# A change to a kernel

A Trainium2 kernel in raw Bass for eight cores. Each change is traced through the code before it is run; then its result is given, and at the end why.

## The inputs

From the reference program:

~~~python
kernel_name = 'mk_decoder_postln_d2_seqx_r8_97d042'
~~~

The reference program's inputs, by name, type and shape, before any split over the cores:

~~~text
x: float32 [32, 100, 256]
ctx_512: float32 [32, 1444, 64]
L0_attn_Wq: float32 [256, 256]
L0_attn_bq: float32 [256]
L0_attn_Wk: float32 [256, 256]
L0_attn_bk: float32 [256]
L0_attn_Wv: float32 [256, 256]
L0_attn_bv: float32 [256]
L0_attn_Wo: float32 [256, 256]
L0_attn_bo: float32 [256]
L0_xattn_Wq: float32 [256, 256]
L0_xattn_Wkv_expand: float32 [512, 64]
L0_xattn_Wout: float32 [256, 256]
L0_ffn_W1: float32 [1024, 256]
L0_ffn_W2: float32 [256, 1024]
L1_attn_w_norm: float32 [256]
L1_attn_w_qkv: float32 [384, 256]
L1_attn_w_out: float32 [256, 256]
L1_xattn_Wq: float32 [2048, 256]
L1_xattn_w_kc_q: float32 [16, 128, 192]
L1_xattn_w_kc_kv: float32 [16, 128, 64]
L1_xattn_W_qr: float32 [16, 192, 64]
L1_xattn_W_kr: float32 [16, 64, 64]
L1_xattn_Wo: float32 [256, 2048]
L1_ffn_w_gate: float32 [1024, 256]
L1_ffn_w_up: float32 [1024, 256]
L1_ffn_w_down: float32 [256, 1024]
~~~

## The kernel

This version passes the check below. Parts that the changes do not touch are left out, as marked.

~~~python
from contextlib import ExitStack
import numpy as np
import concourse.bass as bass
from concourse import mybir
F32 = mybir.dt.float32
F16 = mybir.dt.float16
BF16 = mybir.dt.bfloat16
ALU = mybir.AluOpType
ACT = mybir.ActivationFunctionType
AX = mybir.AxisListType
P = 128
CORES = 8
BY_BATCH = ("x", "ctx_512")
SLOTS = 4
HALF = SLOTS // 2
D = 256
DC = D // P
FF = 1024
FC = FF // P
LAT = 64
# ... lines 21 to 28 left out
EPS = 1e-5
MAGIC = 12582912.0
QMAX, QMIN = 32767.0, -32768.0
ACT_SCALE = 0.1
PART1 = 4 * HD1
NEG = -1.0e30
HPB = 4
VROWS = P // HPB
SUM_ROW = HD0
NPIECE = 3
WSCALE = 64.0
UH = 4
UNITS = HX // UH
PAIRS = NCH // 2
# ... lines 43 to 71 stand in the diff
            taken += 1
LATE = [stage for group in GROUPS[len(GROUPS) - LAG:] for stage in group]
def chunk_keys(c):
    return KP if c < LASTK else KP - 1
def chunk_at(c):
    return c * KP if c < LASTK else LASTK * KP + (c - LASTK) * (KP - 1)
def shape_constants(T):
    ident = np.eye(P, dtype=np.float32)
    causal = np.where(np.tril(np.ones((T, T), bool)), 0.0, NEG).astype(np.float32)
    def heads_of_rows(width):
        return (np.arange(P)[:, None] // width == np.arange(P // width)[None, :]).astype(np.float32)
# ... lines 83 to 102 left out
def decoder_kernel(nc, a):
    B, T, _ = a["x"].shape
# ... lines 105 to 107 left out
    with ExitStack() as ctx:
        def sb(name, shape, dt=F32):
            return ctx.enter_context(nc.sbuf_tensor(name, shape, dt))
        sems = {}
        def sem(name):
            if name not in sems:
                sems[name] = ctx.enter_context(nc.semaphore(name))
            return sems[name]
# ... lines 116 to 119 left out
        ones = sb("ones", [P, P])
# ... lines 121 to 136 left out
        w_a0 = {k: w_a0_all[:, n] for n, k in enumerate(("Wq", "Wk", "Wv", "Wo"))}
# ... lines 138 to 142 left out
        w_f0a = sb("f0_W1", [P, DC, FF])
        w_f0b = sb("f0_W2", [P, FC, D])
        w_norm = sb("w_norm_sb", [T, D])
        NQKV = (H1 + 2 * KV1) * HD1
        w_qkv_i = sb("w_qkv_i", [P, DC, NQKV], BF16)
        w_out_i = sb("w_out_i", [P, DC, D], BF16)
        w_f1g, w_f1d = w_f0a, w_f0b
# ... lines 150 to 154 left out
        def per_pair(name, shape, dt=F32):
            rooms = [sb(f"{name}{n}", [shape[0], HALF, *shape[1:]], dt) for n in range(SLOTS // HALF)]
            return rooms, [rooms[j // HALF][:, j % HALF] for j in range(SLOTS)]
# ... lines 158 to 179 left out
        hid_pair, hid = per_pair("hid", [P, FC, T])
        hid_room = [b[:].rearrange("p f t -> p (f t)") for b in hid]
        w_room = out_w[:].rearrange("p h e -> p (h e)")
        w_qkv, w_out = [w_room[:, at:at + DC * width].rearrange("p (c e) -> p c e", c=DC)
                        for at, width in ((0, NQKV), (DC * NQKV, D))]
        quant = per_slot("quant", [T, D], BF16)
        quantT = per_slot("quantT", [P, DC, T], BF16)
        qkv = [b[0:T, 0:NQKV] for b in hid_room]
        rot = [b[0:T, NQKV:NQKV + (H1 + KV1) * HD1] for b in hid_room]
# ... lines 189 to 195 left out
        normed = attn
# ... lines 197 to 218 left out
        wstat = sb("wstat", [P, 8])
        wtmp = fhid[:].rearrange("p s q -> p (s q)")[:, 0:DC * NQKV].rearrange("p (c e) -> p c e", c=DC)
        room = [prob_ring[:, 2 * i:2 * i + 2, :, :].rearrange("p i s q -> p (i s q)") for i in range(2)]
        used = [0]
        def part(rows, *shape):
            n = int(np.prod(shape))
            at = used[0]
            used[0] += n
            views = [r[0:rows, at:at + n] for r in room]
# ... lines 228 to 239 left out
        psum = ctx.enter_context(nc.psum_tensor("psum", [P, 8, 512], F32))
# ... lines 241 to 244 left out
        front_bank = [psum[:, b, :] for b in (0, 5, 6, 7)]
# ... lines 246 to 254 left out
                    (w_out, a["L1_attn_w_out"].rearrange("(c p) e -> p c e", p=P))]
        x0_loads = [(w_x0kv, a["L0_xattn_Wkv_expand"]),
                    (w_x0q, a["L0_xattn_Wq"].rearrange("(c p) e -> p c e", p=P)),
                    (w_x0o, a["L0_xattn_Wout"].rearrange("(c p) e -> p c e", p=P))]
        f0_loads = [(w_f0a, a["L0_ffn_W1"].rearrange("(c p) e -> p c e", p=P)),
                    (w_f0b, a["L0_ffn_W2"].rearrange("(c p) e -> p c e", p=P))]
        rotary_loads = [(cosx, a["cosx"]), (sinx, a["sinx"]), (cos1, a["cos1"]), (sin1, a["sin1"]),
                        (w_norm, a["L1_attn_w_norm"].to_broadcast([T, D]))]
        gate_up_loads = [(w[:, c, :], a[name].rearrange("(c p) e -> p c e", p=P)[:, c, :])
                         for w, name in ((w_f1g, "L1_ffn_w_gate"), (w_f1u, "L1_ffn_w_up")) for c in range(DC)]
        late_loads = [(w_f1d[:], a["L1_ffn_w_down"].rearrange("(c p) e -> p c e", p=P))]
# ... lines 266 to 272 stand in the diff
                       and (stage in PREP_STAGES or stage[0] == "a1" and stage[2] in ("scores", "turn"))]
        assert len(prep_points) == 3 * HX
        PREPARE = {point: n for n, point in enumerate(prep_points)}
        SPLITS = 2 * DC * 2
        SPLIT_IN = {(("a1", r, "scores"), SLOTS - 1): r for r in range(H1 // HPB)}
        assert len(SPLIT_IN) == SPLITS
        def split_piece(n):
            which, c, half = n // (2 * DC), n // 2 % DC, n % 2
            lo, hi = half * FF // 2, (half + 1) * FF // 2
            return [w_f1s[which][low][:, c, lo:hi] for low in range(2)] + [(w_f1g, w_f1u)[which][:, c, lo:hi]]
        LATE_AFTER = 2
        def half_sem(name, j):
            return sem(f"{name}_{'ab'[j // HALF]}")
        def need(eng, name, j, r=0, R=1):
            eng.wait_ge(sem(name), j * R + r + 1)
# ... lines 288 to 291 left out
        def need_round(eng, name, j, r, R):
            eng.wait_ge(half_sem(name, j), r * HALF + j % HALF + 1)
        FILL = {"x0_pause": 1, "oT1": 1, "ln3": 1, "normed": 2, "quant_x": 3, "quant_xT": 1, "qkv1": 1, "rope": 2, "low1": 3,
                "qT1": 1, "kT1": 1, "kT1_pause": 4, "quant_o": 3, "out_a1": 2}
# ... lines 296 to 300 left out
        def early_bank(n):
            return psum[:, EARLY_BANKS[n % len(EARLY_BANKS)], :]
        NORMS = ("ln1", "ln2", "ln3", "ln4")
        XNORMS = ("ln5", "final")
        def need_nth(eng, name, j, tag, tags):
            if tags is XNORMS:
                eng.wait_ge(sem(name), norm_order.index((tag, j, 0)) + 1)
            else:
                eng.wait_ge(half_sem(name, j), tags.index(tag) * HALF + j % HALF + 1)
        def norm_sem(name, j):
            return sem(name) if name.startswith("xnorm") else half_sem(name, j)
# ... lines 312 to 340 left out
        def unit_items(g):
# ... lines 342 to 361 left out
            if g in ROTATE_STEPS:
                items.append(("rotate", 0, HALF * 4 + ROTATE_STEPS.index(g)))
# ... lines 364 to 367 left out
        def opening():
            late = [[("front", j, stage) for stage in LATE] for j in range(HALF, SLOTS)]
# ... lines 370 to 382 left out
        numbers = {x: n for n, x in enumerate(x for x in ITEMS if x[0] in USES and x[:2] != ("turn", 0))}
        BY_ACT = ("row",)
        act_count = {x: n + 1 for n, x in enumerate(x for x in numbers if x[0] in BY_ACT)}
        dve_count = {x: n + 1 for n, x in enumerate(x for x in numbers if x[0] not in BY_ACT)}
# ... lines 387 to 392 left out
        before, last_in, bank_of, first_use = {}, {}, {}, {}
# ... lines 394 to 396 left out
        before[FIRST_QUERY], first_use[FIRST_QUERY], bank_of[FIRST_QUERY] = [], [], SCORE[:1]
        for at, item in enumerate(ITEMS):
            if item == FIRST_QUERY:
                continue
            if item in numbers and item not in bank_of or item[0] in BEGINS:
                free = [b for b in WORK if b != held and (at > switch or b not in LATE_BANKS)]
# ... lines 403 to 411 left out
        def work_bank(item):
            banks = bank_of[item]
            return psum[:, banks[0]:banks[-1] + 1, :] if len(banks) > 1 else psum[:, banks[0], :]
        @block.sync
        def _(sp):
# ... lines 417 to 435 left out
            load(f0_loads, "f0_weights")
# ... lines 437 to 444 left out
            for h in range(2, HX):
                load_head(h)
                n = h - LATE_AFTER
                if n == 0:
                    for j in (HALF - 1, SLOTS - 1):
                        need(sp, "out_f0", j)
# ... lines 451 to 455 left out
            for j in range(1, SLOTS):
                need_round(sp, "a1_scores", j, H1 // HPB - 1, H1 // HPB)
# ... lines 458 to 473 left out
        def _(pe):
            def mm(out, lhsT, rhs, start=True, stop=True):
                return nc.tensor.matmul(out, lhsT, rhs, start=start, stop=stop)
            pe.wait_ge(sem("constants_set"), 1)
            filler = ones[:].bitcast(BF16)
            def warm(n):
                for _ in range(2 * n):
                    mm(psum[:, ACC, 0:2 * P], filler[:, 0:P], filler)
            warm(WARM)
            pe.wait_ge(sem("x_in"), 48)
            def fill(n):
                for _ in range(2 * n):
                    mm(psum[:, ACC, 0:2 * P], ident_b[:], filler)
            def prepare_head(n):
                h, third = divmod(n, 3)
                i = h % 2
                if third == 0:
                    pe.wait_ge(sem(f"head_weights{i}"), 16 * 3 * (h // 2 + 1))
                    for c in range(2):
                        last = mm(psum[0:QH, 1, c * LAT:(c + 1) * LAT], qrT_h[i][:, c * QH:(c + 1) * QH], krT_h[i])
                    last.then_inc(sem("qrkr"), 1)
                elif third == 1:
                    pe.wait_ge(sem("qrkr_sb"), h + 1)
                    for c in range(2):
                        last = mm(psum[0:KX, 1, 2 * LAT:3 * LAT], kcqT_h[i][:, c, :], qrkr[i][:, c, :], c == 0, c == 1)
                    last.then_inc(sem("cqk"), 1)
                else:
                    if h >= 1:
                        pe.wait_ge(sem("head_stored"), h)
                    if i == 0:
                        pe.wait_ge(sem("head_weights1"), 16 * 3 * (h // 2 + 1))
                        for n in range(2):
                            mm(psum[n * LAT:(n + 1) * LAT, 3, 0:D], kckv_h[n], woT_h[n])
                    pe.wait_ge(sem("cqk_sb"), h + 1)
                    for c in range(DC):
                        last = mm(psum[:, 3, D + c * LAT:D + (c + 1) * LAT], wq_h[i][:, c * P:(c + 1) * P], cqk[i])
# ... lines 510 to 515 left out
            def project(out, lhsT, rhs, chunks):
                for c in range(chunks):
                    last = mm(out, lhsT[:, c, :], rhs[:, c, :], c == 0, c == chunks - 1)
                return last
            def pair_major(out, w, pair, cols):
                for n, m in enumerate(cols):
                    for c in range(DC):
                        last = mm(out[:, n * HALF * T:(n + 1) * HALF * T], w[:, c, m * P:(m + 1) * P], xT_pair[pair][:, :, c, :],
                                  c == 0, c == DC - 1)
                return last
            def split_product(out, w, src):
                terms = [(c, low_w, low_x) for c in range(DC) for low_w, low_x in ((0, 0), (0, 1), (1, 0))]
                for n, (c, low_w, low_x) in enumerate(terms):
                    last = mm(out, w[low_w][c], src[:, c, low_x * T:(low_x + 1) * T], n == 0, n == len(terms) - 1)
                return last
            def attention_round(j, stage):
                tag, r, half = stage
                heads, groups, hd, picks = (H0, H0, HD0, picks0) if tag == "x0" else (H1, KV1, HD1, picks1)
                R = heads // HPB
                bank = front_bank[j]
                if half == "scores":
                    if r == 0:
                        need(pe, *(("x0_qT", j // HALF) if tag == "x0" else ("kT1_sb", j)))
                        need(pe, tag + "_v", j)
                    else:
                        need_round(pe, tag + "_outT", j, r - 1, R)
                    need_round(pe, tag + "_kblock", j, r, R)
                    mm(bank[0:T, 0:HPB * T], ident_b[0:T, 0:T], mask[:], True, False)
                    if tag == "x0":
                        last = mm(bank[0:T, 0:HPB * T], qT[j][:, r // (P // HD0 // HPB), :],
                                  kblock[j][:, r % 2, :, :], False, True)
                    else:
                        last = mm(bank[0:T, 0:HPB * T], qpartsT[j][:, r, :], kblock1[j][:, r % 2, :, :], False, True)
                    last.then_inc(half_sem(tag + "_scores", j), 1)
                elif half == "values":
                    need_round(pe, tag + "_exp", j, r, R)
                    if r > 0:
                        need_round(pe, tag + "_kept", j, r - 1, R)
                    for h in range(HPB):
                        last = mm(bank[h * VROWS:(h + 1) * VROWS, PVC:PVC + T], vaug[j][:, (r * HPB + h) * groups // heads, :],
                                  probsT[j][:, h, :])
                    last.then_inc(half_sem(tag + "_values", j), 1)
                else:
                    if half == "turn":
                        need_round(pe, tag + "_shifted", j, r, R)
# ... lines 561 to 563 left out
                    if r > 0:
                        need_round(pe, tag + "_outT", j, r - 1, R)
                        last = mm(bank[0:T, PVC:PVC + HPB * (hd + 1)], outT[j], picks[:].rearrange("p h d -> p (h d)"))
                    last.then_inc(half_sem(tag + "_turned", j), 1)
            def front(j, stage):
# ... lines 569 to 571 left out
                elif stage == "xT0":
                    mm(bank[0:LAT, DC * T:(DC + 1) * T], ctx_head[:, j, :], ident[0:T, 0:T])
                    flip(bank, xf[j]).then_inc(sem("xT0"), 1)
                elif stage == "qk0":
# ... lines 576 to 579 left out
                    pair_major(bank, w_a0["Wk" if j % HALF else "Wq"], j // HALF, range(DC)).then_inc(sem("qk0"), 1)
                elif stage == "v0":
                    if j % HALF == 0:
                        need(pe, "exp_relu", j)
                        pe.wait_ge(sem("a0_more"), 16 * len(a0_more_loads))
                        pair_major(bank, w_a0["Wv"], j // HALF, range(DC)).then_inc(sem("v0"), 1)
                elif stage == "kv_x0":
                    pe.wait_ge(sem("phi_v"), (j // HALF + 1) * DC)
                    pe.wait_ge(sem("x0_weights"), 16 * len(x0_loads))
                    for m in range(DC):
                        mm(bank[:, m * T:(m + 1) * T], w_x0kv[:, m * P:(m + 1) * P], ctx_headT[j][:])
                    mm(bank[0:T, DC * T:DC * T + D], ctx_headT[j][:], w_x0kv[:, D:2 * D]).then_inc(sem("kv_x0"), 1)
                elif stage == "out_a0":
                    need(pe, "context0", j)
                    need(pe, "x0_v", j)
                    mm(bank[0:T, 0:D], ones[0:1, 0:T], bo[0:1, :], True, False)
                    for c in range(DC):
                        last = mm(bank[0:T, 0:D], kv0[j][:, c, :], w_a0["Wo"][:, c, :], False, c == DC - 1)
# ... lines 598 to 601 left out
                elif stage == "q_x0":
                    if j % HALF == 0:
                        need(pe, "xT1_sb", j | 1)
                        pe.wait_ge(sem("tables"), 16 * len(table_loads))
                        pair_major(bank, w_x0q, j // HALF, range(DC)).then_inc(sem("q_x0"), 1)
                elif stage == "oT1":
                    need_round(pe, "x0_attn", j, H0 // HPB - 1, H0 // HPB)
                    flip(bank, attn[j]).then_inc(sem("oT1"), 1)
                elif stage == "out_x0":
                    need(pe, "oT1_sb", j)
                    project(bank[0:T, 0:D], xT[j], w_x0o, DC).then_inc(sem("out_x0"), 1)
# ... lines 613 to 627 stand in the diff
                elif stage == "quant_xT":
                    need(pe, "quant_x", j)
                    flip(bank.bitcast(BF16), quant[j], BF16).then_inc(sem("quant_xT"), 1)
                elif stage == "qkv1":
                    need(pe, "quant_xT_sb", j)
                    project(bank[0:T, 0:NQKV], quantT[j], w_qkv_i, DC).then_inc(sem("qkv1"), 1)
                elif stage in ("qT1", "kT1"):
                    need(pe, "low1", j)
                    if stage == "kT1":
                        need(pe, "qT1_sb", j)
# ... lines 638 to 648 left out
            def project_heads(out, j, first, end):
                released(pe, ("sums", j * UNITS + end * UNITS // (HX // 2) - 1, 0))
                for h in range(first, end):
                    last = mm(out[0:T, 0:D], ctxn[h // UH][:, h % UH * T:(h % UH + 1) * T], out_w[:, h, :],
                              h == 0, h == HX // 2 - 1)
                return last
            def project_down(out, j, first, end):
                pe.wait_ge(sem("late_weights"), 16 * len(late_loads))
                for c in range(first, end):
                    if c == first or c % HPB == 0:
                        released(pe, ("up", j, c // HPB))
                    last = mm(out[0:T, 0:D], fhid[:, c // HPB, c % HPB * T:(c % HPB + 1) * T], w_f1d[:, c, :],
                              c == 0, c == FC - 1)
                return last
            def turn_keys(out, j, k):
                for c in range(k * CPIECE, (k + 1) * CPIECE):
                    K, at = chunk_keys(c), chunk_at(c) - chunk_at(k * CPIECE)
                    last = nc.tensor.transpose(out[0:LAT, at:at + K], key[j][0:K, c, :], ident[0:K, 0:K])
# ... lines 667 to 678 left out
            def score_chunk(n):
# ... lines 680 to 691 left out
                K, at = chunk_keys(c), chunk_at(c)
                out = psum[0:K, SCORE[n % len(SCORE)], 0:UQ]
                mm(out, keyT_hi[j][:, at:at + K], q_hl[U % 3][:], True, False)
                mm(out, keyT_lo[j][:, at:at + K], q_hm[U % 3][:], False, True).then_inc(sem("chunk_scores"), 1)
            def value_pair(g):
# ... lines 697 to 700 left out
                for s in range(2):
                    c = 2 * p + s
                    K = chunk_keys(c)
                    for half in range(2):
                        last = mm(psum[half * LAT:(half + 1) * LAT, ACC, 0:HU], key[U // UNITS][0:K, c, :],
                                  prob[g % 4][0:K, s, half * HU:(half + 1) * HU], c == 0, c == NCH - 1)
                last.then_inc(sem("pairs_used"), 1)
            def walk(items):
                for item in items:
# ... lines 710 to 755 left out
                    elif what == "max":
# ... lines 757 to 763 left out
                        for s, q in enumerate((q_hl, q_odd)):
                            rows = slice(s * LAT, (s + 1) * LAT)
                            last = mm(out[0:T, s, 0:hi - lo], q[i % 3][rows, heads * T:(heads + 1) * T], keyT_hi[j][rows, lo:hi])
# ... lines 767 to 769 left out
                    elif what == "row":
                        pe.wait_ge(sem("umax"), (i + 1))
                        for h in range(UH):
                            last = mm(out[LAT:LAT + 1, h * T:(h + 1) * T], umax[:, h:h + 1], ident_m[0:T, 0:T])
                        last.then_inc(sem("work_ready"), 1)
                    elif what == "sums":
# ... lines 776 to 782 left out
                        for n, part_of in enumerate(parts):
                            K = KP if n < 2 else chunk_keys(NCH - 1)
                            for half in range(2):
                                last = mm(out[half * LAT:(half + 1) * LAT, 0:HU], ones[0:K, 0:LAT],
                                          part_of[0:K, half * HU:(half + 1) * HU], n == 0, n == len(parts) - 1)
# ... lines 788 to 791 left out
                        need(pe, "ln5", i)
                        flip(out, y[i]).then_inc(sem("work_ready"), 1)
                    elif what in ("gate", "up"):
                        released(pe, ("flip", i, 0))
                        pe.wait_ge(sem("w_split"), SPLITS)
                        for n in range(HPB):
                            m = k * HPB + n
                            last = split_product(out[:, n * T:(n + 1) * T],
                                                 [[w[:, c, m * P:(m + 1) * P] for c in range(DC)] for w in w_f1s[what == "up"]],
                                                 xTf)
                        last.then_inc(sem("work_ready"), 1)
# ... lines 803 to 809 stand in the diff
                fill(FILL.get(stage, 0))
                if (stage, j) in PREPARE:
                    prepare_head(PREPARE[stage, j])
                if (stage, j) in EARLY_KEYS:
                    early_keys(EARLY_KEYS[stage, j])
            walk(ITEMS)
        @block.scalar
        def _(act):
            def run(out, in_, func=ACT.Copy, **kw):
                return nc.scalar.activation(out, in_, func, **kw)
            def measure_weights():
                act.wait_ge(sem("a1_weights"), 16 * len(a1_loads))
                run(wtmp, w_qkv[:], ACT.Abs, accum_out=wstat[:, 0:1]).then_inc(sem("wabs_qkv"), 1)
                act.wait_ge(sem("wabs_qkv"), 1)
                run(wtmp[:, :, 0:D], w_out[:], ACT.Abs, accum_out=wstat[:, 1:2]).then_inc(sem("wabs"), 1)
            def prepare_head(n):
                h, third = divmod(n, 3)
                i = h % 2
                if third == 0:
                    act.wait_ge(sem("qrkr"), h + 1)
                    run(qrkr[i].rearrange("p c d -> p (c d)"), psum[0:QH, 1, 0:2 * LAT]).then_inc(sem("qrkr_sb"), 1)
                elif third == 1:
                    act.wait_ge(sem("cqk"), h + 1)
                    run(cqk[i], psum[:, 1, 2 * LAT:3 * LAT]).then_inc(sem("cqk_sb"), 1)
                else:
# ... lines 835 to 837 left out
                    if i == 0:
                        run(out_w[:, h // 2, :], psum[:, 3, 0:D])
                    run(score_w[:, 0, :, h, :], psum[:, 3, D:D + DC * LAT].rearrange("p (c d) -> p c d", c=DC), scale=WSCALE)\
# ... lines 841 to 843 left out
            def front(j, stage):
                bank = front_bank[j]
                if isinstance(stage, tuple):
                    tag, r, half = stage
                    R, hd = (H0 // HPB, HD0) if tag == "x0" else (H1 // HPB, HD1)
                    if half == "values":
                        need_round(act, tag + "_values", j, r, R)
                        run(outT[j], bank[:, PVC:PVC + T]).then_inc(half_sem(tag + "_outT", j), 1)
                    elif half != "scores":
                        need_round(act, tag + "_turned", j, r, R + 1)
                        if half == "turn":
                            run(probsT[j][:], bank[0:T, 0:HPB * T].rearrange("p (h t) -> p h t", h=HPB), ACT.Exp,
                                scale=hd ** -0.5).then_inc(half_sem(tag + "_exp", j), 1)
                        if r > 1:
                            need_round(act, tag + "_attn", j, r - 2, R)
                        if r > 0:
                            run(out_raw[j][:, 0:HPB * (hd + 1)], bank[0:T, PVC:PVC + HPB * (hd + 1)])\
                                .then_inc(half_sem(tag + "_kept", j), 1)
                elif stage in ("xT0", "xT1", "oT1", "xT2"):
# ... lines 863 to 866 left out
                elif stage == "qk0":
                    need(act, "qk0", j)
                    pair, n = divmod(j, HALF)
                    for c in range(DC):
                        z = bank[:, c * HALF * T:(c + 1) * HALF * T].rearrange("p (s t) -> p s t", s=HALF)
                        run(expq_pair[pair][:, :, n, c, :], z, ACT.Exp, bias=b_a0[:, n, c:c + 1])
                        last = run(reluq_pair[pair][:, :, n, c, :], z, ACT.Relu, bias=b_a0[:, n, c:c + 1])
                    last.then_inc(sem("exp_relu"), 1)
                elif stage == "kv_x0":
                    need(act, "kv_x0", j)
                    act.wait_ge(sem("tables_set"), 1)
                    run(kT0[j][:], two(bank)).then_inc(sem("kT0"), 1)
                    run(vaug[j][:, :, 0:HD0], bank[0:T, DC * T:DC * T + D].rearrange("p (h d) -> p h d", h=H0))\
                        .then_inc(sem("x0_v"), 1)
                elif stage == "q_x0":
                    if j % HALF == 0:
# ... lines 883 to 889 stand in the diff
                            run(hid[i][:], hid[i][:], ACT.Gelu_apprx_tanh).then_inc(sem("gelu"), 1)
                elif stage == "normed":
                    need(act, "ln3", j)
                    run(normed[j][:], xf[j][:], ACT.Square, accum_out=stat[j][:, 10:11]).then_inc(sem("squares"), 1)
                elif stage in ("quant_xT", "quant_oT"):
                    need(act, stage, j)
                    run(quantT[j][:], two(bank.bitcast(BF16))).then_inc(sem(stage + "_sb"), 1)
                elif stage == "rope":
                    need(act, "rotated", j)
                    q = rot[j][:, 0:H1 * HD1].rearrange("t (h d) -> t h d", d=HD1)
# ... lines 900 to 904 left out
                elif stage == "qT1":
                    need(act, "qT1", j)
# ... lines 907 to 924 left out
            def exp_chunk(n):
# ... lines 926 to 930 left out
                K = chunk_keys(n % NCH)
                run(prob[g % 4][0:K, s, :], psum[0:K, SCORE[n % len(SCORE)], 0:UQ], ACT.Exp).then_inc(sem("chunk_exp"), 1)
            def walk(items):
                for item in items:
# ... lines 935 to 939 left out
                    elif what == "context":
# ... lines 941 to 944 left out
                        run(ctxn[u // 2][:, u % 2 * HU:(u % 2 + 1) * HU], psum[:, ACC, 0:HU]).then_inc(sem("context_copied"), 1)
# ... lines 946 to 970 left out
            for stage, j in front_order():
                if (stage, j) == (ROUND_AT, 0):
# ... lines 973 to 977 left out
                    early_keys(EARLY_KEYS[stage, j])
                if (stage, j) in SPLIT_IN:
                    split_high(SPLIT_IN[stage, j])
            walk(ITEMS)
        @block.vector
        def _(dve):
            V = nc.vector
            dve.wait_ge(sem("x_in"), 48)
            dve.wait_ge(sem("tables"), 16 * len(table_loads))
            V.tensor_copy(ident_b[:], ident[:])
# ... lines 988 to 998 stand in the diff
                dve.wait_ge(sem("wscale"), 3)
                dve.wait_ge(sem("wabs"), 1)
                for n, (w, wi, width) in enumerate(((w_qkv, w_qkv_i, NQKV), (w_out, w_out_i, D))):
                    t = wtmp[:, :, 0:width]
                    V.tensor_scalar(t, w[:], wstat[:, 4 + n:5 + n], MAGIC, ALU.mult, ALU.add).then_inc(sem("wround"), 1)
                    dve.wait_ge(sem("wround"), 3 * n + 1)
                    V.tensor_scalar(t, t, MAGIC, -1.0, ALU.subtract, ALU.max).then_inc(sem("wround"), 1)
                    dve.wait_ge(sem("wround"), 3 * n + 2)
                    V.tensor_scalar(wi[:], t, 1.0, None, ALU.min).then_inc(sem("wround"), 1)
                    dve.wait_ge(sem("wround"), 3 * n + 3)
# ... lines 1009 to 1012 left out
            def normalise(j, tag, tags, name, out, t, st):
                need_nth(dve, name + "_rstd", j, tag, tags)
                V.tensor_scalar(out[:], t[:], st[:, 6:7], st[:, 9:10], ALU.subtract, ALU.mult).then_inc(sem(tag), 1)
            def residual(j, ready, tag):
                need(dve, ready, j)
                V.tensor_tensor(xf[j][:], front_bank[j][0:T, 0:D], xf[j][:], ALU.add).then_inc(sem("vector_step"), 1)
                after_step(dve, "vector_step")
                variance(j, tag, NORMS, "norm", xf[j], stat[j])
            def attention_round(j, stage):
                tag, r, half = stage
                heads, hd = (H0, HD0) if tag == "x0" else (H1, HD1)
                R = heads // HPB
                bank = front_bank[j]
                raw = bank[0:T, 0:HPB * T].rearrange("p (h t) -> p h t", h=HPB)
                if half == "scores":
                    need_round(dve, tag + "_scores", j, r, R)
                    V.tensor_reduce(rowmax[j][:], raw, AX.X, ALU.max).then_inc(sem("vector_step"), 1)
                    after_step(dve, "vector_step")
                    V.tensor_tensor(scores[j][:], raw, rowmax[j][:].unsqueeze(2).broadcast_to([T, HPB, T]),
                                    ALU.subtract).then_inc(half_sem(tag + "_shifted", j), 1)
                elif half != "turn" and r > 0:
                    need_round(dve, tag + "_kept", j, r - 1, R)
# ... lines 1035 to 1038 left out
                    at = (r - 1) * HPB * hd
                    V.tensor_tensor(attn[j][:, at:at + HPB * hd].rearrange("p (h d) -> p h d", h=HPB),
                                    sums[:, :, 0:hd], rs.unsqueeze(2).broadcast_to([T, HPB, hd]), ALU.mult)\
                        .then_inc(half_sem(tag + "_attn", j), 1)
            def quantise(pair, src, col, tag):
# ... lines 1044 to 1048 left out
                V.tensor_scalar(both[:, :, 3:4], both[:, :, 0:1], EPS, None, ALU.max).then_inc(sem("vector_step"), 1)
                after_step(dve, "vector_step")
                V.reciprocal(both[:, :, 4:5], both[:, :, 3:4]).then_inc(sem("vector_step"), 1)
                V.tensor_scalar(both[:, :, 11:12], both[:, :, 3:4], wstat[0:T, col:col + 1], None, ALU.mult)
                after_step(dve, "vector_step")
                V.tensor_scalar(both[:, :, 5:6], both[:, :, 4:5], 127.0, None, ALU.mult).then_inc(sem("vector_step"), 1)
                after_step(dve, "vector_step")
                for j in pair:
                    rounded = V.tensor_scalar(src[j][:], src[j][:], stat[j][:, 5:6], MAGIC, ALU.mult, ALU.add)
                rounded.then_inc(sem("vector_step"), 1)
                after_step(dve, "vector_step")
                for j in pair:
                    V.tensor_scalar(quant[j][:], src[j][:], MAGIC, 127.0, ALU.subtract, ALU.min).then_inc(sem(tag), 1)
            def front(j, stage):
# ... lines 1063 to 1065 left out
                elif stage == "qk0":
                    need(dve, "exp_relu", j)
                    pair, n = divmod(j, HALF)
                    both = reluq_pair[pair][:, :, n]
                    V.scalar_tensor_tensor(out=both, in0=expq_pair[pair][:, :, n], scalar=1.0, in1=both,
                                           op0=ALU.min, op1=ALU.add).then_inc(sem("phi"), 1)
                elif stage == "v0":
                    pair = j // HALF
                    if j % HALF == 0:
                        need(dve, "v0", pair)
                        need(dve, "phi", j | 1)
                        for c in range(DC):
                            V.scalar_tensor_tensor(out=kv0_pair[pair][:, :, c, :], scalar=b_a0[:, 2, c:c + 1],
                                                   in0=bank[:, c * HALF * T:(c + 1) * HALF * T].rearrange("p (s t) -> p s t", s=HALF),
                                                   in1=reluq_pair[pair][:, :, 1, c, :],
                                                   op0=ALU.add, op1=ALU.mult).then_inc(sem("phi_v"), 1)
                        dve.wait_ge(sem("phi_v"), (pair + 1) * DC)
                    for c in range(DC):
                        last = V.tensor_tensor_scan(expq[j][:, 0, c, :], ones[:, 0:T], kv0[j][:, c, :], 0.0,
                                                    ALU.mult, ALU.add)
                    last.then_inc(sem("vector_step"), 1)
                    after_step(dve, "vector_step")
                    V.scalar_tensor_tensor(out=kv0[j][:], in0=reluq[j][:, 0, :, :], scalar=HD0 ** -0.5,
                                           in1=expq[j][:, 0, :, :], op0=ALU.mult, op1=ALU.mult)\
                        .then_inc(sem("context0"), 1)
                elif stage == "out_a0":
                    residual(j, "out_a0", "ln1")
                elif stage == "out_x0":
                    residual(j, "out_x0", "ln2")
                elif stage == "out_f0":
# ... lines 1096 to 1110 stand in the diff
                            after_step(dve, "vector_step")
                            V.tensor_scalar(hid[i][:], hid[i][:], MAGIC, ACT_SCALE, ALU.subtract, ALU.mult)\
                                .then_inc(sem("grid"), 1)
                elif stage == "quant_x":
                    need(dve, "rms", j)
                    dve.wait_ge(sem("rotary"), 16 * len(rotary_loads))
                    scaled = V.scalar_tensor_tensor(out=normed[j][:], in0=xf[j][:], scalar=stat[j][:, 13:14],
                                                    in1=w_norm[:], op0=ALU.mult, op1=ALU.mult)
                    if j % HALF == HALF - 1:
                        scaled.then_inc(sem("vector_step"), 1)
                        after_step(dve, "vector_step")
                        quantise((j - 1, j), normed, 6, "quant_x")
                elif stage == "qkv1":
                    need(dve, "qkv1", j)
                    V.tensor_scalar(qkv[j][:], bank[0:T, 0:NQKV], stat[j][:, 11:12], None, ALU.mult)\
                        .then_inc(sem("qkv1_sb"), 1)
                elif stage == "rope":
                    need(dve, "rot_sin", j)
                    n = (H1 + KV1) * HD1
                    V.tensor_tensor(qkv[j][:, 0:n], qkv[j][:, 0:n], cos1[:], ALU.mult).then_inc(sem("vector_step"), 1)
                    after_step(dve, "vector_step")
                    V.tensor_tensor(rot[j][:], rot[j][:], qkv[j][:, 0:n], ALU.add).then_inc(sem("rotated"), 1)
# ... lines 1133 to 1143 left out
                elif stage == "quant_o":
                    if j % HALF == HALF - 1:
                        need_round(dve, "a1_attn", j, H1 // HPB - 1, H1 // HPB)
                        quantise((j - 1, j), attn, 7, "quant_o")
                elif stage == "out_a1":
                    need(dve, "out_a1", j)
                    V.scalar_tensor_tensor(out=xf[j][:], in0=bank[0:T, 0:D], scalar=stat[j][:, 11:12],
                                           in1=xf[j][:], op0=ALU.mult, op1=ALU.add).then_inc(sem("vector_step"), 1)
                    after_step(dve, "vector_step")
                    variance(j, "ln4", NORMS, "norm", xf[j], stat[j])
            def prepare_head(n):
                h, third = divmod(n, 3)
                if third == 2:
                    dve.wait_ge(sem("head_high"), h + 1)
                    V.scalar_tensor_tensor(out=score_w[:, 1, :, h, :], scalar=WSCALE, in1=score_w[:, 0, :, h, :],
                                           in0=psum[:, 3, D:D + DC * LAT].rearrange("p (c d) -> p c d", c=DC),
                                           op0=ALU.mult, op1=ALU.subtract).then_inc(sem("head_stored"), 1)
# ... lines 1161 to 1170 left out
            def walk(items):
                for item in items:
# ... lines 1173 to 1181 left out
                    elif what == "gate":
                        need(dve, "tanh", i, k, 2)
                        V.scalar_tensor_tensor(out=fhid[:, k, :], in0=fhid[:, k, :], scalar=1.0, in1=w[:, 0:HPB * T],
                                               op0=ALU.add, op1=ALU.mult).then_inc(sem("dve_read"), 1)
                    elif what == "up":
                        released(dve, ("gate", i, k))
                        V.scalar_tensor_tensor(out=fhid[:, k, :], in0=w[:, 0:HPB * T], scalar=0.5 / WSCALE ** 2, in1=fhid[:, k, :],
                                               op0=ALU.mult, op1=ALU.mult)\
# ... lines 1190 to 1199 left out
                    elif what == "down":
                        V.tensor_tensor(y[i][:], w[0:T, 0:D], y[i][:], ALU.add).then_inc(sem("dve_read"), 1)
# ... lines 1202 to 1204 left out
                    elif what == "query":
                        dve.wait_ge(sem("q_high"), (i + 1))
                        for part, high, at in ((w[0:LAT, 0:HU], q_hl[i % 3][0:LAT, 0:HU], 0),
                                               (w[LAT:P, 0:HU], q_odd[i % 3][LAT:P, :], HU)):
                            low = V.scalar_tensor_tensor(out=q_hl[i % 3][LAT:P, at:at + HU], in0=part, scalar=1.0 / WSCALE,
                                                         in1=high, op0=ALU.mult, op1=ALU.subtract)
# ... lines 1211 to 1221 left out
                    elif what == "sums":
# ... lines 1223 to 1227 left out
                        V.tensor_tensor(c, c, w[:, 0:HU], ALU.mult).then_inc(sem("dve_read"), 1)
                    elif what == "out":
                        V.tensor_tensor(x[i][:], w[0:T, 0:D], x[i][:], ALU.add).then_inc(sem("dve_read"), 1)
                        released(dve, item)
                    elif what == "ln5":
                        variance(i, "ln5", XNORMS, "xnorm", x[i], xstat[i])
                    elif what == "final":
                        variance(i, "final", XNORMS, "xnorm", y[i], xstat[i])
                    elif what == "ln5_end" and i == SLOTS - 1:
                        normalise(i, "ln5", XNORMS, "xnorm", y[i], x[i], xstat[i])
                    elif what == "final_end" and i == SLOTS - 1:
# ... lines 1239 to 1245 stand in the diff
                if (stage, j) == ("quant_o", HALF - 1):
                    prepare_head(3 * HX - 1)
# ... lines 1248 to 1254 stand in the diff
        def _(pool):
            G = nc.gpsimd
            G.memset(ones[:], 1.0)
            G.memset(mhalf[:], -0.5)
            G.memset(eps[:], EPS)
            G.memset(minus[:], -1.0)
            G.memset(scale[:], WSCALE)
            G.memset(per_d[:], 1.0 / D).then_inc(sem("constants_set"), 1)
            for j in range(SLOTS):
                G.memset(vaug[j][:], 1.0)
# ... lines 1265 to 1268 left out
            def root(j, tag, tags, name, st):
                need_nth(pool, name + "_var", j, tag, tags)
                G.tensor_tensor(st[:, 8:9], st[:, 7:8], eps[0:T, :], ALU.add).then_inc(sem("pool_step"), 1)
# ... lines 1272 to 1277 left out
                G.tensor_tensor(st[:, 10:11], st[:, 6:7], st[:, 9:10], ALU.mult).then_inc(sem("pool_step"), 1)
                after_step(pool, "pool_step")
                G.tensor_tensor(st[:, 11:12], st[:, 10:11], minus[0:T, :], ALU.mult).then_inc(norm_sem(name + "_rstd", j), 1)
            def block_keys(j, tag, r):
                heads, rows, blocks, keysT = (H0, rows0, kblock, kT0) if tag == "x0" else (H1, rows1, kblock1, kpartsT)
                per = rows.shape[1] // HPB
                if r >= 2:
                    need_round(pool, tag + "_scores", j, r - 2, heads // HPB)
                at = r % per * HPB
                G.tensor_tensor(blocks[j][:, r % 2, :, :],
                                keysT[j][:, r // per:r // per + 1, :].broadcast_to([P, HPB, T]),
                                rows[:, at:at + HPB].unsqueeze(2).broadcast_to([P, HPB, T]), ALU.mult)\
                    .then_inc(half_sem(tag + "_kblock", j), 1)
            def front(j, stage):
                if isinstance(stage, tuple):
                    tag, r, half = stage
                    if half == "scores" and r + 1 < (H0 if tag == "x0" else H1) // HPB:
# ... lines 1295 to 1298 left out
                elif stage in ("out_a0", "out_x0", "out_f0", "out_a1"):
                    tag = {"out_a0": "ln1", "out_x0": "ln2", "out_f0": "ln3", "out_a1": "ln4"}[stage]
                    root(j, tag, NORMS, "norm", stat[j])
                elif stage == "normed":
                    need(pool, "squares", j)
                    G.tensor_tensor(stat[j][:, 12:13], stat[j][:, 10:11], per_d[0:T, :], ALU.mult)\
                        .then_inc(sem("pool_step"), 1)
                    after_step(pool, "pool_step")
                    G.tensor_tensor(stat[j][:, 14:15], stat[j][:, 12:13], eps[0:T, :], ALU.add)\
# ... lines 1308 to 1311 left out
                elif stage == "qkv1":
# ... lines 1313 to 1317 left out
                    half = HD1 // 2
                    G.tensor_tensor(r3[:, :, 0:half], q3[:, :, half:HD1], s3[:, :, 0:half], ALU.mult)
                    G.tensor_tensor(r3[:, :, half:HD1], q3[:, :, 0:half], s3[:, :, half:HD1], ALU.mult)\
# ... lines 1321 to 1326 left out
            def split_low(n):
# ... lines 1328 to 1330 left out
                G.tensor_tensor(w, w, scale[:].broadcast_to([P, FF // 2]), ALU.mult).then_inc(sem("pool_step"), 1)
                after_step(pool, "pool_step")
                G.tensor_tensor(low, w, high, ALU.subtract).then_inc(sem("w_split"), 1)
            def rotate_keys(j, n):
                half = LAT // 2
                sx = sinx[:].rearrange("p (c d) -> p c d", c=NCH)
                if n == 0:
# ... lines 1338 to 1341 left out
                    G.tensor_tensor(keyrot[:, :, 0:half], ctx_tok[j][:, :, half:LAT], sx[:, :, 0:half], ALU.mult)
                elif n == 1:
                    G.tensor_tensor(keyrot[:, :, half:LAT], ctx_tok[j][:, :, 0:half], sx[:, :, half:LAT], ALU.mult)\
                        .then_inc(sem("pool_step"), 1)
                    after_step(pool, "pool_step")
                elif n == 2:
                    G.tensor_tensor(ctx_tok[j][:], ctx_tok[j][:], cosx[:].rearrange("p (c d) -> p c d", c=NCH),
                                    ALU.mult).then_inc(sem("pool_step"), 1)
                    after_step(pool, "pool_step")
                else:
                    G.tensor_tensor(key[j][:], ctx_tok[j][:], keyrot[:], ALU.add).then_inc(sem("keys_rotated"), 1)
            def add_probabilities(g):
# ... lines 1354 to 1359 left out
                K = chunk_keys(2 * p)
                old = prob[(g - 1) % 4] if p == 1 else psums
                G.tensor_tensor(psums[0:K, :, :], old[0:K, :, :], prob[g % 4][0:K, :, :], ALU.add)\
                    .then_inc(sem("prob_sum"), 1)
                if p == PAIRS - 1:
# ... lines 1365 to 1367 left out
                    G.tensor_tensor(ptotal[0:KP, :], psums[0:KP, 0, :], psums[0:KP, 1, :], ALU.add)\
# ... lines 1369 to 1381 left out
            for stage, slot in front_order():
                front(slot, stage)
                if slot == HALF - 1 and stage in ROTATE_AT:
# ... lines 1385 to 1392 left out
    T = v["x"].shape[1]
# ... lines 1394 to 1424 left out
~~~

## The check

Each version is built for the chip and then run in the instruction-level simulator with its race detector on. The run must end, and the outputs must be finite and agree with the reference within bounds. A version can fail by a data race, a semaphore race, a deadlock, NaN or inf, wrong values, a read of memory that it has not written, or a refusal by the build. The simulator fills memory that was never written with NaN and refuses most reads of bytes that still belong to an earlier tile.

## Change 1, to the kernel above

~~~diff
--- before.py
+++ after.py
@@ -43,29 +43,20 @@
 CPIECE = NCH // NPIECE
 FRONT = (["xT0", "qk0", "v0", "kv_x0", "out_a0", "ln1", "xT1", "q_x0"]
          + [("x0", r, half) for r in range(H0 // HPB) for half in ("scores", "turn", "values")] + ["x0_pause", ("x0", H0 // HPB, "last")]
-         + ["oT1", "out_x0", "ln2", "xT2", "hid_a", "hid_pause", "hid_b", "out_f0", "ln3", "normed", "quant_x",
+         + ["oT1", "out_x0", "ln2", "xT2", "hid_a", "hid_pause", "out_f0", "ln3", "normed", "quant_x",
             "quant_xT", "qkv1", "rope", "low1", "qT1", "kT1", "kT1_pause"]
          + [("a1", r, half) for r in range(H1 // HPB) for half in ("scores", "turn", "values")] + ["a1_pause", ("a1", H1 // HPB, "last")]
          + ["quant_o", "quant_oT", "out_a1"])
 LAG = 1
-LONG_LAG = 3
-GROW = "hid_a"
-SHRINK = "quant_xT"
 STARTS = [t for t, stage in enumerate(FRONT) if not isinstance(stage, tuple) or stage[2] == "turn" or stage[1:] == (0, "scores")]
 GROUPS = [FRONT[lo:hi] for lo, hi in zip(STARTS, STARTS[1:] + [len(FRONT)])]
-def group_of(stage):
-    return next(g for g, group in enumerate(GROUPS) if stage in group)
-def lag_of(g):
-    grown = max(0, g - group_of(GROW) + 1)
-    shrunk = max(0, g - group_of(SHRINK) + 1)
-    return max(LAG, min(LONG_LAG, LAG + grown) - shrunk)
 def front_order():
     taken = 0
     for g in range(len(GROUPS)):
         for stage in GROUPS[g]:
             for j in range(HALF):
                 yield stage, j
-        while taken < g + 1 - lag_of(g):
+        while taken < g + 1 - LAG:
             for stage in GROUPS[taken]:
                 for j in range(HALF, SLOTS):
                     yield stage, j
@@ -266,7 +257,8 @@
         ROTATE_AT = [FRONT[FRONT.index(first) + n] for first in (("x0", H0 // HPB - 1, "turn"), ("a1", 0, "turn"))
                      for n in range(4)]
         ROTATE_STEPS = range(6, 30, 3)
-        ROUND_AT = "hid_b"
+        ROUND_AT = "hid_a"
+        HID_BANKS = ((0, 2), (5, 4), (6, 1), (7, 3))
         PREP_STAGES = ("normed", "quant_x", "quant_xT", "qkv1", "rope", "low1", "qT1", "kT1")
         PREP_SLOTS = (1, 3)
         prep_points = [(stage, j) for stage, j in front_order() if j in PREP_SLOTS
@@ -613,15 +605,14 @@
                 elif stage == "xT2":
                     need(pe, "ln2", j)
                     flip(bank, xf[j]).then_inc(sem("xT2"), 1)
-                elif stage in ("hid_a", "hid_b"):
-                    second = stage == "hid_b"
-                    if second:
-                        need_round(pe, "rounded", j, 0, 2)
-                    else:
-                        need(pe, "xT2_sb", j | 1)
-                        pe.wait_ge(sem("f0_weights"), 16 * len(f0_loads))
-                    at = second * HPB + j % HALF * (HPB // HALF)
-                    pair_major(bank, w_f0a, j // HALF, range(at, at + HPB // HALF)).then_inc(half_sem("hid0", j), 1)
+                elif stage == "hid_a":
+                    need(pe, "xT2_sb", j | 1)
+                    pe.wait_ge(sem("f0_weights"), 16 * len(f0_loads))
+                    for n, b in enumerate(HID_BANKS[j]):
+                        if b == 3:
+                            pe.wait_ge(sem("wscale"), 1)
+                        at = (j % HALF * 2 + n) * (FC // 4)
+                        pair_major(psum[:, b, :], w_f0a, j // HALF, range(at, at + FC // 4)).then_inc(half_sem("hid0", j), 1)
                 elif stage == "out_f0":
                     need(pe, "gelu", j)
                     project(bank[0:T, 0:D], hid[j], w_f0b, FC).then_inc(sem("out_f0"), 1)
@@ -803,7 +794,7 @@
                     elif what == "down":
                         project_down(out, i, EARLY_DOWN if i == SLOTS - 2 else 0, FC).then_inc(sem("work_ready"), 1)
             for stage, j in front_order():
-                if (stage, j) == (ROUND_AT, 0):
+                if (stage, j) == ("hid_pause", 0):
                     pe.wait_ge(sem("wabs"), 1)
                     mm(psum[:, 3, 0:2], ones[:], wstat[:, 0:2]).then_inc(sem("wabs_sum"), 1)
                 front(j, stage)
@@ -883,7 +874,7 @@
                         need(act, "q_x0", j // HALF)
                         run(qT_pair[j // HALF][:].rearrange("p s c t -> p c s t"),
                             bank[:, 0:DC * HALF * T].rearrange("p (c s t) -> p c s t", c=DC, s=HALF)).then_inc(sem("x0_qT"), 1)
-                elif stage == "hid_b":
+                elif stage == "hid_pause":
                     if j % 2 == 1:
                         for i in (j - 1, j):
                             need(act, "grid", i)
@@ -988,11 +979,12 @@
             V.tensor_copy(ident_h[:], ident[:])
             V.tensor_scalar(ident_m[:], ident[:], -1.0, None, ALU.mult)
             V.tensor_copy(mask[:], causal[:].unsqueeze(1).broadcast_to([T, HPB, T])).then_inc(sem("tables_made"), 1)
-            def round_weights():
+            def weight_scales():
                 dve.wait_ge(sem("wabs_sum"), 1)
                 V.tensor_scalar(wstat[:, 2:3], psum[:, 3, 0:1], 1.0 / (D * NQKV), EPS, ALU.mult, ALU.max)
                 V.tensor_scalar(wstat[:, 3:4], psum[:, 3, 1:2], 1.0 / (D * D), EPS, ALU.mult, ALU.max)\
                     .then_inc(sem("wscale"), 1)
+            def round_weights():
                 dve.wait_ge(sem("wscale"), 1)
                 V.reciprocal(wstat[:, 4:6], wstat[:, 2:4]).then_inc(sem("wscale"), 1)
                 V.tensor_scalar(wstat[:, 6:8], wstat[:, 2:4], 1.0 / 127.0, None, ALU.mult).then_inc(sem("wscale"), 1)
@@ -1096,15 +1088,15 @@
                     residual(j, "out_f0", "ln3")
                 elif stage in ("ln1", "ln2", "ln3"):
                     normalise(j, stage, NORMS, "norm", xf[j], xf[j], stat[j])
-                elif stage in ("hid_a", "hid_b"):
-                    half = int(stage == "hid_b")
-                    at = half * HPB + j % HALF * (HPB // HALF)
-                    h = hid_pair[j // HALF][:, :, at:at + HPB // HALF, :].rearrange("p s m t -> p m s t")
-                    need_round(dve, "hid0", j, half, 2)
-                    V.tensor_scalar(h, bank[:, 0:HPB * T].rearrange("p (m s t) -> p m s t", m=HPB // HALF, s=HALF),
-                                    1.0 / ACT_SCALE, MAGIC, ALU.mult, ALU.add).then_inc(half_sem("rounded", j), 1)
-                    if half and j % HALF == HALF - 1:
-                        need_round(dve, "rounded", j, 1, 2)
+                elif stage == "hid_a":
+                    for n, b in enumerate(HID_BANKS[j]):
+                        at = (j % HALF * 2 + n) * (FC // 4)
+                        h = hid_pair[j // HALF][:, :, at:at + FC // 4, :].rearrange("p s m t -> p m s t")
+                        dve.wait_ge(half_sem("hid0", j), j % HALF * 2 + n + 1)
+                        V.tensor_scalar(h, psum[:, b, 0:HPB * T].rearrange("p (m s t) -> p m s t", m=FC // 4, s=HALF),
+                                        1.0 / ACT_SCALE, MAGIC, ALU.mult, ALU.add).then_inc(half_sem("rounded", j), 1)
+                    if j % HALF == HALF - 1:
+                        dve.wait_ge(half_sem("rounded", j), 4)
                         for i in (j - 1, j):
                             V.tensor_scalar(hid[i][:], hid[i][:], MAGIC + QMAX, MAGIC + QMIN, ALU.min, ALU.max)\
                                 .then_inc(sem("vector_step"), 1)
@@ -1239,7 +1231,9 @@
                         normalise(i, "final", XNORMS, "xnorm", y[i], y[i], xstat[i])
             for stage, j in front_order():
                 front(j, stage)
-                if (stage, j) == (ROUND_AT, HALF - 1):
+                if (stage, j) == ("hid_pause", 0):
+                    weight_scales()
+                if (stage, j) == (ROUND_AT, SLOTS - 1):
                     round_weights()
                 if PREPARE.get((stage, j), 0) > 0:
                     prepare_head(PREPARE[stage, j] - 1)
@@ -1248,7 +1242,7 @@
                 if (stage, j) in EARLY_KEYS:
                     k = EARLY_KEYS[stage, j]
                     lower_keys(0, k, early_bank(k)).then_inc(sem("early_low"), 1)
-                if (stage, j) == ("hid_a", SLOTS - 1):
+                if (stage, j) == ("qT1", SLOTS - 1):
                     ones_row(0)
             walk(ITEMS)
         @block.gpsimd
~~~

### Trace

1. Hunks in order.
 - FRONT loses "hid_b". LONG_LAG, GROW, SHRINK, `group_of` and `lag_of` go, and `front_order` uses LAG=1 everywhere.
 - ROUND_AT becomes "hid_a". HID_BANKS gives slots 0 to 3 the banks (0,2), (5,4), (6,1), (7,3).
 - PE "hid_a" writes two banks per slot and increments `hid0` twice. Bank 3 gets a wait on `wscale`. The `rounded` wait of "hid_b" goes.
 - The PE sum into `psum[:, 3, 0:2]` moves to ("hid_pause", 0).
 - ACT's gelu moves to "hid_pause".
 - DVE's `round_weights` splits in two: `weight_scales` after ("hid_pause", 0), the rest after ("hid_a", 3).
 - DVE "hid_a" rounds two banks, then clamps and regrids the pair.
 - `ones_row(0)` moves from ("hid_a", 3) to ("qT1", 3).

2. The new order. Non-tuple stages are one-stage groups, and with LAG=1 the second pair trails by one group. Around the change: xT2 0,1; ln2 2,3; hid_a 0,1; xT2 2,3; hid_pause 0,1; hid_a 2,3; out_f0 0,1; hid_pause 2,3; ln3 0,1; out_f0 2,3; normed 0,1; ln3 2,3; quant_x 0,1; normed 2,3. The old formula ended in `max(LAG, ...)`, and far past "quant_xT" it gave 1, so the tail built with `LATE` keeps one group. PE, ACT, DVE and Pool walk the same generator.

3. Column coverage. `at = (j % HALF * 2 + n) * (FC // 4)` with FC=8 gives 0, 2 for the even slot and 4, 6 for the odd one, each `range(at, at + 2)`. All eight blocks of the pair are covered once. `pair_major` writes 2 * HALF * T = 4T columns, and DVE reads `0:HPB * T` = 4T of the same bank as m=2, s=2. The view `hid_pair[...][:, :, at:at + 2, :]` in order p m s t matches the PE layout. The width 4T is what the removed stages put in a bank, so the one-bank limit holds.

4. Accumulation bits. Within a bank, n=0 runs c=0 with start and c=1 without, and only then does n=1 start. The Trainium skill's PSUM page says a start clears the bits of the whole bank; the first group is complete by then, so nothing is lost.

5. `hid0` counts. Per half, PE increments 1, 2 (even slot) and 3, 4 (odd slot). DVE waits `j % HALF * 2 + n + 1`: slot 0 for 1, 2; slot 1 for 3, 4; slots 2 and 3 repeat this on the b semaphore. One engine increments, in matmul order, which the PSUM page states is completion order. `rounded` gains four increments per half, and `dve.wait_ge(half_sem("rounded", j), 4)` precedes the clamps that reread all of `hid`.

6. Does removing PE's `rounded` wait expose a bank? It guarded the second write into the same bank. Each hid bank is now written once. The next writer of banks 0, 5, 6, 7 is out_f0, with `need(pe, "gelu", j)`. Gelu for a pair follows `need(act, "grid", i)`, which DVE issues after `rounded` reaches 4. All four reads of the pair are then finished.

7. Bank 3. PE at ("hid_pause", 0) waits `wabs` and writes columns 0:2. DVE reads them in `weight_scales`, the second read incrementing `wscale` to 1. PE slot 3, n=1 waits `wscale` ≥ 1 before writing. The first read carries no increment, but it is earlier on a queue that the skill calls strict FIFO, and the start-to-start DRAIN keeps it before the second one's completion. Later increments of `wscale` come only from DVE after that point, so no other increment can meet the wait of 1.

8. Can bank 3 deadlock? DVE's `weight_scales` waits `wabs_sum`, from PE at ("hid_pause", 0). PE got there past hid_a 0,1 and xT2 2,3; xT2 needs ln2 of 2,3, issued by DVE before hid_a 0. `wabs` comes from `measure_weights`; its ACT call site under `(ROUND_AT, 0)` is partly left out. If it sits there, ACT reaches it after xT2 0,1 and needs only the weight load. DVE increments `wscale` before entering hid_a 2, so PE's wait at slot 3 is not behind DVE's wait for that same matmul. No cycle appears.

9. Banks 2 and 4 against `fill`, which writes `psum[:, ACC, 0:2 * P]`. ACC's number is left out; fills coexist with front stages and with prepare_head's banks 1 and 3, so 2 or 4 is likely. Last fill before: oT1 2,3, a PE write, earlier on PE. Next fill: ln3 slot 0. Between them PE runs out_f0 0 and 1, each waiting gelu, hence after DVE's reads of banks 2 and 4. The pair that trails uses 1 and 3 instead, so a fill at ln3 0,1 while DVE may still be on slots 2,3 cannot touch its banks.

10. Bank 1 against `prepare_head`. Its first PE write is at ("normed", 1). out_f0 2 and 3 precede this on PE and wait gelu 3 and 4 in count, so DVE has finished banks 6, 1, 7 and 3. The third==2 writes into bank 3 are later still.

11. Moved weight work. ROUND_AT on DVE is after ("hid_a", 3). `round_weights` waits `wscale` 1, then 3, and `wabs` before rewriting `wtmp`. quant_x 0,1, first reader of `wstat` column 6, is later on DVE. PE's use of `w_qkv_i` follows quant_xT and so follows quant_x. ACT's overwrite of `out_w[:, 0, :]`, which holds `w_qkv`, is at prepare n=2, at ("normed", 3); there `need(act, "ln3", 3)` follows a DVE instruction issued after `round_weights` and its `wround` waits. Ordered even without the omitted lines 835-837.

12. ACT's gelu at "hid_pause": `if j % 2 == 1` loops both slots of the pair and waits `grid` for each. For pair 0, grid is issued at hid_a 1 on DVE, ahead of `weight_scales`. The `gelu` increments stay in order 0,1,2,3. `need(pe, "gelu", j)` counts match.

13. `prep_points` picks stages by name, so its length is unchanged and the assert holds. FILL has no hid_b key. `PREPARE` is consistent across PE, ACT and DVE since all three use `front_order`.

14. `ones_row(0)`: its body and EARLY_KEYS, EARLY_BANKS are left out. It stays on DVE, before `walk`, and the printed lines show no reader of a ones row earlier than the walk. Whether early keys use bank 2 or 4 around hid_a cannot be seen; no printed line shows a clash.

15. Weighing. No printed line gives a race, cycle or wrong index. The riskiest new access is hid_a slot 3 into bank 3, closed by `pe.wait_ge(sem("wscale"), 1)`; next is the fill into ACC, closed by out_f0's gelu wait. The remaining doubt is the unseen placement of early keys and `ones_row`. The forecast is a pass.

Verdict before the run: it passes the check (chance of passing: 82 in 100).

### Result

The version passed the check. It also gave the right result on a Trainium2 chip.

## Why change 1 passed

A near version failed with a data race:

~~~text
PsumBankConflict: PSUM bank conflict (core 0): DVE READ(psum) and the earlier PE WRITE(psum) both use PSUM bank 4, partitions 0-31, and nothing orders them: the earlier instruction is PE instruction #347 and engine DVE is only synchronized with PE instructions through #342.
Prior Instruction I-734 :  PE Matmult wait:S[wabs]>=1 out=[dt.float32@psum_set+2548:[[4096, 128], [1, 2]]] in=[dt.float32@wstat_set:[[8, 128], [1, 2]], dt.float32@ones_set:[[128, 128], [1, 128]]] start_tensor_calc=True stop_tensor_calc=True tile_size=(128, 128) tile_position=(0, 0)  update:S[wabs_sum]++1
[cut]
~~~

From that version to this one:

~~~diff
--- before.py
+++ after.py
@@ -610,4 +610,6 @@
                     pe.wait_ge(sem("f0_weights"), 16 * len(f0_loads))
                     for n, b in enumerate(HID_BANKS[j]):
+                        if b == 3:
+                            pe.wait_ge(sem("wscale"), 1)
                         at = (j % HALF * 2 + n) * (FC // 4)
                         pair_major(psum[:, b, :], w_f0a, j // HALF, range(at, at + FC // 4)).then_inc(half_sem("hid0", j), 1)
@@ -795,5 +797,5 @@
                 if (stage, j) == ("hid_pause", 0):
                     pe.wait_ge(sem("wabs"), 1)
-                    mm(psum[:, 4, 500:502], ones[:], wstat[:, 0:2]).then_inc(sem("wabs_sum"), 1)
+                    mm(psum[:, 3, 0:2], ones[:], wstat[:, 0:2]).then_inc(sem("wabs_sum"), 1)
                 front(j, stage)
                 fill(FILL.get(stage, 0))
@@ -978,9 +980,10 @@
             V.tensor_scalar(ident_m[:], ident[:], -1.0, None, ALU.mult)
             V.tensor_copy(mask[:], causal[:].unsqueeze(1).broadcast_to([T, HPB, T])).then_inc(sem("tables_made"), 1)
+            def weight_scales():
+                dve.wait_ge(sem("wabs_sum"), 1)
+                V.tensor_scalar(wstat[:, 2:3], psum[:, 3, 0:1], 1.0 / (D * NQKV), EPS, ALU.mult, ALU.max)
+                V.tensor_scalar(wstat[:, 3:4], psum[:, 3, 1:2], 1.0 / (D * D), EPS, ALU.mult, ALU.max)\
+                    .then_inc(sem("wscale"), 1)
             def round_weights():
-                dve.wait_ge(sem("wabs_sum"), 1)
-                V.tensor_scalar(wstat[:, 2:3], psum[:, 4, 500:501], 1.0 / (D * NQKV), EPS, ALU.mult, ALU.max)
-                V.tensor_scalar(wstat[:, 3:4], psum[:, 4, 501:502], 1.0 / (D * D), EPS, ALU.mult, ALU.max)\
-                    .then_inc(sem("wscale"), 1)
                 dve.wait_ge(sem("wscale"), 1)
                 V.reciprocal(wstat[:, 4:6], wstat[:, 2:4]).then_inc(sem("wscale"), 1)
@@ -1229,4 +1232,6 @@
             for stage, j in front_order():
                 front(j, stage)
+                if (stage, j) == ("hid_pause", 0):
+                    weight_scales()
                 if (stage, j) == (ROUND_AT, SLOTS - 1):
                     round_weights()
~~~

The weakest place is the small matmul that sums the weight statistics at ("hid_pause", 0). With LAG=1, PE issues hid_a 0,1, then xT2 2,3, then that sum, without waiting for DVE's reads of slots 0 and 1.

The near version put it in `psum[:, 4, 500:502]`. Offset 2548 in the message is 4*512+500, so that is bank 4. Bank 4 also holds slot 1's second block, from `HID_BANKS` entry `(5, 4)`. The printed part of the message does not name the DVE read. Of the printed lines, only the hid_a rounding of slot 1 reads bank 4 at this point, and it waits for no PE instruction past slot 1's last hid_a matmul. The numbers fit: #342 is that matmul, #343 to #346 are the xT2 transposes of slots 2 and 3 at two each (the body of `flip` is left out), and #347 is the sum. Columns do not separate the two accesses: the PSUM page says engines must be kept apart by bank × quadrant.

Here the sum goes to `psum[:, 3, 0:2]`. In the hid stages bank 3 belongs only to slot 3, which PE reaches later. That write is held by `pe.wait_ge(sem("wscale"), 1)`, and `weight_scales` increments `wscale` on its second read of the sum.

`weight_scales` runs on DVE at ("hid_pause", 0), ahead of hid_a 2. Left after ("hid_a", 3), it would make PE and DVE wait on each other (not run).

The trace in hindsight. Steps 7 and 8 decided it: bank 3 with the `wscale` wait, and the early `weight_scales` that avoids a cycle. The trace did not ask why the sum avoids banks 2 and 4.

Step 2 is false in "Non-tuple stages are one-stage groups": "x0_pause" and "a1_pause" each share a group with the following "last" tuple. The order around the change is still right.

Step 7's "start-to-start DRAIN keeps it before" is false as support: the Vector page says an op that is not held starts earlier. FIFO order remains.

Steps 8, 9 and 14 rested on left-out lines: the call site of `measure_weights`, ACC (guessed as 2 or 4), and the early keys and `ones_row`. The pass shows no fault there, but not the values guessed.

To carry over. When a change spreads a stage over more PSUM banks, check each small matmul parked in spare columns of those banks against pending reads by other engines, by bank rather than by column. When a wait guards the reuse, check that the read it waits for is issued before the reading engine needs the guarded write.
